# A change to a kernel

A Trainium2 kernel in raw Bass for eight cores. Each change is traced through the code before it is run; then its result is given, and at the end why.

## The inputs

From the reference program:

~~~python
kernel_name = 'mk_vit_tower_d1_tok_img256_r4_15c676'
~~~

The reference program's inputs, by name, type and shape, before any split over the cores:

~~~text
x: float32 [32, 64, 64, 64]
L0_tok_ln_q_w: float32 [64]
L0_tok_ln_q_b: float32 [64]
L0_tok_Wq: float32 [64, 64]
L0_tok_ln_kv_w: float32 [64]
L0_tok_ln_kv_b: float32 [64]
L0_tok_Wkv: float32 [128, 64]
L0_tok_proj_w: float32 [64, 64]
L0_tok_proj_b: float32 [64]
L0_attn_f_in_proj_w: float32 [256, 64]
L0_attn_f_in_proj_b: float32 [256]
L0_attn_f_x_proj_w: float32 [384, 128]
L0_attn_f_x_proj_b: float32 [384]
L0_attn_f_dt_bias: float32 [128]
L0_attn_f_A_log: float32 [128, 16]
L0_attn_f_D_skip: float32 [128]
L0_attn_f_out_proj_w: float32 [64, 128]
L0_attn_f_out_proj_b: float32 [64]
L0_attn_b_in_proj_w: float32 [256, 64]
L0_attn_b_in_proj_b: float32 [256]
L0_attn_b_x_proj_w: float32 [384, 128]
L0_attn_b_x_proj_b: float32 [384]
L0_attn_b_dt_bias: float32 [128]
L0_attn_b_A_log: float32 [128, 16]
L0_attn_b_D_skip: float32 [128]
L0_attn_b_out_proj_w: float32 [64, 128]
L0_attn_b_out_proj_b: float32 [64]
L0_attn_norm_w: float32 [64]
L0_attn_norm_b: float32 [64]
L0_attn_conv_w: float32 [64, 1, 3]
L0_attn_conv_b: float32 [64]
L0_ffn_gate_w: float32 [64, 16]
L0_ffn_gate_b: float32 [16]
L0_ffn_w1: float32 [16, 64, 128]
L0_ffn_w2: float32 [16, 64, 128]
L0_ffn_w3: float32 [16, 128, 64]
~~~

## The kernel

This version passes the check below. Parts that the changes do not touch are left out, as marked.

~~~python
from contextlib import contextmanager
import concourse.bass as bass
from concourse import mybir
F32 = mybir.dt.float32
F16 = mybir.dt.float16
BF16 = mybir.dt.bfloat16
ALU = mybir.AluOpType
ACT = mybir.ActivationFunctionType
AX = mybir.AxisListType
CORES = 8
BATCH, C, SIDE, STRIDE, HEADS = 32 // CORES, 64, 64, 4, 8
T = (SIDE // STRIDE) ** 2
N = STRIDE * STRIDE
PIX = N * T
HALVES = 2
STEPS = BATCH // HALVES
COLS = STEPS * T
DI, SN = 128, 16
SP = DI // HEADS
EXPERTS, HID = 16, 128
EPS = 1e-5
BANK = 512
CH = 2 * BANK
KCH = PIX // CH
RUNS = [("f", 0), ("f", 1), ("b", 0), ("b", 1)]
WIDE = HALVES * T
LANDINGS, DECAYS, STATES, HIDDENS, ACTS = 8, 8, 16, 4, 4
PAIRS = N // 2
PIECES = [(k, 2) for k in range(0, N - 2, 2)] + [(N - 2, 1), (N - 1, 1)]
PICKS = HALVES * T // 128
PE_AT = [
    {"skip": 0, "dtp": 1, "b": 2, "c": 2},
    {"skip": 1, "out": 0, "variance": 0, "xi": 1, "dtp": 2, "b": 3, "c": 3},
    {"skip": 1, "out": 0, "variance": 0, "xi": 1, "dtp": 2, "b": 3, "c": 3},
    {"skip": 1, "out": 0, "centre": 1, "variance": 1, "gate": 2, "turn": 4},
]
ACT_AT = [
# ... lines 38 to 62 stand in the diff
         ("lnq_w", 1), ("lnq_b", 1), ("lnkv_w", 1), ("lnkv_b", 1), ("proj_b", 1)]
for _d in "fb":
    PARTS += [(_d + "_win", 512), (_d + "_wx", 384), (_d + "_wo", 128 if _d == "f" else 64), (_d + "_alog", 16), (_d + "_bxi", 1),
              (_d + "_bz", 1), (_d + "_bdt", 1), (_d + "_dtb", 1), (_d + "_bB", 1), (_d + "_bC", 1),
              (_d + "_skip", 128), (_d + "_bo", 1)]
PARTS += [("norm_w", 1), ("norm_b", 1), ("conv_w", 3), ("conv_b", 1), ("gate", 32), ("gate_b", 16), ("rank", 16)]
AT, _n = {}, 0
for _name, _w in PARTS:
    AT[_name] = (_n, _w)
    _n += _w
PACKED = _n
EARLY = AT["f_win"][0]
class Core:
    def __init__(self, nc):
        self.nc = nc
        self.sems = {}
        self.weights_in = nc.alloc_semaphore("weights_in")
        self.out_written = nc.alloc_semaphore("out_written")
        self.pack = nc.alloc_sbuf_tensor("pack", [128, PACKED], F32)
        self.bsel = nc.alloc_sbuf_tensor("bsel", [128, 4 * 128], F16)
        self.rsel = nc.alloc_sbuf_tensor("rsel", [96, 4 * 128], BF16)
        self.psel = nc.alloc_sbuf_tensor("psel", [128, 4 * 128], BF16)
# ... lines 85 to 87 left out
        self.cols = nc.alloc_sbuf_tensor("cols", [128, 16], F32)
        self.neg_a = nc.alloc_sbuf_tensor("neg_a", [128, 2 * SP], F32)
        self.h = nc.alloc_sbuf_tensor("h", [128, COLS], F32)
        self.x = nc.alloc_sbuf_tensor("x_norm", [128, COLS], F32)
        self.wo_centred = nc.alloc_sbuf_tensor("wo_centred", [128, C], F32)
        self.w_raw = nc.alloc_sbuf_tensor("w_raw", [128, 2 * EXPERTS * HID], F32)
        self.ident = nc.alloc_sbuf_tensor("ident", [128, 128], F32)
        self.w3 = nc.alloc_sbuf_tensor("w3", [128, EXPERTS * C], F32)
        self.arena_words = 39200
        self.arena = nc.alloc_sbuf_tensor("arena", [128, self.arena_words], F32)
        self.psum = nc.alloc_psum_tensor("psum", [128, 8 * BANK], F32)
        self.used = 0
    def p(self, name, i=0, w=None):
        at, width = AT[name]
# ... lines 102 to 107 left out
    def stage(self):
        self.used, self.sems = 0, {}
# ... lines 110 to 113 left out
    def take(self, words, dtype=F32):
        at, self.used = self.used, self.used + words
        assert self.used <= self.arena_words, self.used
        view = self.arena[:, at:at + words]
        return view if dtype == F32 else view.bitcast(dtype)
    def bank(self, b, n=1):
        return self.psum[:, b * BANK:(b + n) * BANK]
def attention_and_tower(core, xin, params, bsel, rsel, psel, weights, out):
    nc, p, S = core.nc, core.p, core.sem
    xt = [core.take(PIX) for _ in range(STEPS)]
    scaled = core.take(3 * 128)
    xsq = core.take(PIX)
    kq = core.take(PIX)
    mean_t = core.take(8 * T)
    v = [core.take(PIX) for _ in range(STEPS)]
    rf, rf_sq, q_musq, q_rstd, q, av_sum = (core.take(T) for _ in range(6))
    musq = core.take(CH)
    rstd = [core.take(CH) for _ in range(2)]
    prob = [core.take(CH) for _ in range(STEPS)]
    gain = core.take(CH)
    hi = core.take(CH // 2, F16)
    prob16 = core.take(CH // 2, F16)
    top, den, rden = (core.take(TQ) for _ in range(3))
    slot = [core.bank(0, 2), core.bank(2, 2)]
    rows = core.bank(4, 2)
    small = core.bank(6)
    qb = core.bank(7)
    folds, fold_cols, late_folds = core.bank(4), core.bank(5), qb[:, T:]
    fold_out = small[:, 0:1]
    core.used = 0
    t = Tower(core)
    tower_sem = lambda name: core.sem("tower_" + name)
    q_bias, o_bias = core.cols[:, 0:1], core.cols[:, 2:3]
# ... lines 147 to 158 left out
        at = slot_uses.index((kind, s, c)) - 2
        return None if at < 0 else (S(slot_freed[slot_uses[at][0]]), KCH * slot_uses[at][1] + slot_uses[at][2] + 1)
    def chunk(c):
        return slice(c * CH, (c + 1) * CH)
    with nc.Block() as block:
        @block.sync
        def _(sp):
            def load_pixels(s):
                for c in range(KCH):
                    sp.dma_start(xt[s][:, chunk(c)], xin[s][:, chunk(c)]).then_inc(S(f"x_in{s}_{c}"), 16)
# ... lines 169 to 175 left out
            for kept, source in zip((core.w_raw, core.ident, core.w3), weights):
                sp.dma_start(kept[:, :], source).then_inc(core.weights_in, 16)
            tower_sync(sp, core, t, tower_sem, out)
        @block.gpsimd
        def _(pool):
            def mean(s, par):
                for c in range(KCH):
                    pool.wait_ge(S(f"x_in{s}_{c}"), 16)
                pool.wait_ge(S("rf_sum"), s)
                x = xt[par]
                pool.tensor_tensor(mean_t, x[:, 0:8 * T], x[:, 8 * T:16 * T], ALU.add).then_inc(S("mean_part"), 1)
                for i, n in enumerate((4, 2)):
                    pool.wait_ge(S("mean_part"), 3 * s + i - 2)
                    pool.tensor_tensor(mean_t[:, 0:n * T], mean_t[:, 0:n * T], mean_t[:, n * T:2 * n * T], ALU.add)\
# ... lines 190 to 193 left out
                pool.tensor_tensor(rf, mean_t[:, 0:T], mean_t[:, T:2 * T], ALU.add).then_inc(S("rf_sum"), 1)
            def weigh_prob(s):
                pool.wait_ge(S("s_exp"), s + 1)
                pool.tensor_tensor(gain, prob[s], rstd[s], ALU.mult).then_inc(S("gain"), 1)
                pool.wait_ge(S("gain"), s + 1)
                pool.wait_ge(S("inv_den"), s + 1)
                pool.tensor_tensor(by_n(prob[s]), by_n(gain), bcast_n(rden, N), ALU.mult).then_inc(S("prob"), 1)
            def halve_early(s, c):
                pool.wait_ge(S("av"), KCH * s + c + 1)
                early = by_n(v[s])[:, :, c * TQ:(c + 1) * TQ]
                pool.tensor_tensor(early[:, 0:8], early[:, 0:8], early[:, 8:16], ALU.add).then_inc(S("av_half"), 1)
# ... lines 205 to 213 left out
        def _(act):
            def pre_x(s, c):
                if s > 0 and c == 0:
                    act.wait_ge(S("sum_x2"), s)
                act.wait_ge(S(f"x_in{s}_{c}"), 16)
                act.activation(xsq[:, chunk(c)], xt[s][:, chunk(c)], ACT.Square).then_inc(S("x_sq"), 1)
            def pre_rf(s):
                act.wait_ge(S("rf_sum"), s + 1)
                act.activation(rf_sq, rf, ACT.Square, scale=1.0 / N).then_inc(S("rf_sq"), 1)
            def base(s):
                act.wait_ge(S("bias_o"), 1)
                act.activation(core.h[:, bass.ds(s * T, T)], rf, ACT.Identity, bias=o_bias, scale=1.0 / N)\
                   .then_inc(S("h_base"), 1)
            def pre_q_square(s):
                act.wait_ge(S("q_stats"), s + 1)
                act.activation(q_musq, small[:, 0:T], ACT.Square, scale=1.0 / N).then_inc(S("q_musq"), 1)
            def pre_q_rstd(s):
# ... lines 231 to 233 left out
                act.activation(q_rstd, q_rstd, ACT.Exp, scale=-0.5).then_inc(S("q_rstd"), 1)
            def pre_x_square(s):
# ... lines 236 to 238 left out
                act.activation(musq, rows, ACT.Square).then_inc(S("x_musq"), 1)
            def pre_x_rstd(s, par):
# ... lines 241 to 243 left out
                act.activation(rstd[par], rstd[par], ACT.Exp, scale=-0.5).then_inc(S("x_rstd"), 1)
            def v_out(s, c):
                act.wait_ge(S("v_mm"), KCH * s + c + 1)
                act.activation(v[s][:, c * CH:(c + 1) * CH], slot_of("v", s, c), ACT.Copy).then_inc(S("v_out"), 1)
# ... lines 248 to 250 left out
            def prob_high(s):
# ... lines 252 to 254 left out
                act.activation(hi, prob[s], ACT.Copy).then_inc(S("prob_hi"), 1)
# ... lines 256 to 285 left out
            act.activation(core.neg_a[:, 0:SP], p("f_alog"), ACT.Exp)
            act.activation(core.neg_a[:, SP:2 * SP], p("b_alog"), ACT.Exp).then_inc(S("a_exp"), 1)
# ... lines 288 to 304 left out
        def _(dve):
            def mean_first(c):
# ... lines 307 to 311 left out
                dve.tensor_tensor(mean_t[:, 0:CH], xt[0][:, chunk(0)] if c == 1 else mean_t[:, 0:CH],
                                  xt[0][:, chunk(c)], ALU.add).then_inc(S("mean_first"), 1)
            def mean_last():
                dve.wait_ge(S("mean_first"), KCH - 1)
                dve.tensor_tensor(mean_t[:, 0:2 * T], mean_t[:, 0:2 * T], mean_t[:, 2 * T:4 * T], ALU.add)\
                   .then_inc(S("mean_first"), 1)
                dve.wait_ge(S("mean_first"), KCH)
                dve.tensor_tensor(rf, mean_t[:, 0:T], mean_t[:, T:2 * T], ALU.add).then_inc(S("rf_sum"), 1)
            def scale_weights():
                dve.wait_ge(S("params_in"), 16)
                dve.tensor_scalar(scaled[:, 0:128], p("wq"), p("lnq_w"), None, ALU.mult)
                dve.tensor_scalar(scaled[:, 128:256], p("wk"), p("lnkv_w"), None, ALU.mult)
                dve.tensor_scalar(scaled[:, 256:384], p("wv"), p("lnkv_w"), None, ALU.mult).then_inc(S("fold_scaled"), 1)
            def fold():
# ... lines 326 to 329 left out
                dve.tensor_copy(core.cols[:, 1:2], fold_cols[:, 1:2])
                dve.tensor_scalar(core.cols[:, 0:1], fold_cols[:, 0:1], C ** -0.5, None, ALU.mult).then_inc(S("folded"), 1)
            def fold_out_bias():
                dve.wait_ge(S("bias_o_mm"), 1)
                dve.tensor_tensor(core.cols[:, 2:3], fold_out, p("proj_b"), ALU.add).then_inc(S("bias_o"), 1)
            def fold_late():
                dve.wait_ge(S("late_params_in"), 64)
                for i, d in enumerate("fb"):
                    dve.tensor_tensor(core.cols[:, 3 + i:4 + i], p(d + "_bdt"), p(d + "_dtb"), ALU.add)
                dve.wait_ge(S("late_fold_mm"), 1)
                dve.tensor_copy(core.wo_centred[:, :], late_folds[:, 0:C])
                dve.tensor_copy(core.cols[:, 5:6], late_folds[:, C:C + 1])
                dve.tensor_tensor(core.cols[:, 6:7], late_folds[:, C + 1:C + 2], p("b_bxi"), ALU.add)
                dve.tensor_tensor(core.cols[:, 7:8], late_folds[:, C + 2:C + 3], p("b_bz"), ALU.add)
                dve.tensor_scalar(p("b_win"), p("b_win"), p("norm_w"), None, ALU.mult)
                dve.wait_ge(S("a_exp"), 1)
                dve.tensor_scalar(core.neg_a[:, :], core.neg_a[:, :], -1.0, None, ALU.mult).then_inc(S("folded"), 1)
            def pre_q_var(s):
                dve.wait_ge(S("q_musq"), s + 1)
                dve.tensor_tensor(q_rstd, small[:, T:2 * T], q_musq, ALU.subtract).then_inc(S("q_var"), 1)
            def pre_q(s):
                dve.wait_ge(S("q_rstd"), s + 1)
                dve.wait_ge(S("q_mm"), s + 1)
                dve.tensor_tensor(qb[:, 0:T], qb[:, 0:T], q_rstd, ALU.mult).then_inc(S("q_scaled"), 1)
            def pre_x(s, par):
                dve.wait_ge(S("sum_x2"), s + 1)
                dve.wait_ge(S("x_musq"), s + 1)
                dve.tensor_tensor(rstd[par], rows, musq, ALU.subtract).then_inc(S("x_var"), 1)
            def weigh_k(s, c):
# ... lines 359 to 363 left out
                dve.tensor_tensor(kq[:, c * CH:(c + 1) * CH].rearrange("p (n t) -> p n t", t=T),
                                  slot_of("k", s, c).rearrange("p (n t) -> p n t", t=T), bcast_n(q, CH // T), ALU.mult)\
                   .then_inc(S("kq"), 1)
            def split_prob(s):
# ... lines 368 to 370 left out
                dve.scalar_tensor_tensor(prob16, hi, p("dup"), prob[s], ALU.mult, ALU.add).then_inc(S("prob16"), 1)
            def weigh_v(s, c):
# ... lines 373 to 376 left out
                dve.tensor_tensor(quarter, by_n(slot_of("p", s, c)), quarter, ALU.mult).then_inc(S("av"), 1)
            def halve_v(s, i):
# ... lines 379 to 382 left out
                dve.tensor_tensor(av_sum if i == 3 else w[:, 0:n], w[:, 0:n], w[:, n:2 * n], ALU.add)\
                   .then_inc(S("av_sum" if i == 3 else "av_part"), 1)
            def halve_first(s):
                dve.wait_ge(S("av"), KCH * (s + 1))
                late = by_n(v[s])[:, :, EARLY_HALVES[s] * TQ:T]
                dve.tensor_tensor(late[:, 0:8], late[:, 0:8], late[:, 8:16], ALU.add).then_inc(S("av_part"), 1)
                dve.wait_ge(S("av_half"), sum(EARLY_HALVES[0:s + 1]))
            def finish(s):
                dve.wait_ge(S("o_mm"), s + 1)
                dve.wait_ge(S("h_base"), s + 1)
                cols = core.h[:, bass.ds(s * T, T)]
                dve.tensor_tensor(cols, qb[:, T:2 * T], cols, ALU.add).then_inc(S("h_out"), 1)
            def scale_scores(s):
                dve.wait_ge(S("scores"), s + 1)
                dve.wait_ge(S("x_rstd"), s + 1)
                dve.tensor_tensor(prob[s], rows, rstd[s], ALU.mult).then_inc(S("s_scaled"), 1)
            def centre_scores(s):
# ... lines 400 to 402 left out
                dve.tensor_tensor(by_n(prob[s]), by_n(prob[s]), bcast_n(top, N), ALU.subtract).then_inc(S("s_centred"), 1)
            def sum_exp(s):
                dve.wait_ge(S("s_exp"), s + 1)
                dve.tensor_reduce(den, prob[s].rearrange("p (n t) -> p t n", n=N), AX.X, ALU.add).then_inc(S("s_den"), 1)
# ... lines 407 to 466 left out
        def _(pe):
            def quarters(weights, source):
                for half in range(2):
                    for g in range(4):
                        view = by_n(source)[:, half * 8:half * 8 + 8, g * TQ:(g + 1) * TQ]
                        mm = pe.matmul(rows[32 * g:32 * g + 32, half * BANK:(half + 1) * BANK], weights, view,
                                       start=True, stop=True)
                return mm
# ... lines 475 to 481 left out
            def fold_out_bias():
                pe.wait_ge(S("q_var"), 1)
                pe.matmul(fold_out, p("proj"), core.cols[:, 1:2], start=True, stop=True).then_inc(S("bias_o_mm"), 1)
            def fold_late():
# ... lines 486 to 489 left out
                for i, at in ((1, 0), (2, 256)):
                    mm = pe.matmul(late_folds[:, C + i:C + i + 1], p("b_win", at, 128), p("norm_b"), start=True, stop=True)
                mm.then_inc(S("late_fold_mm"), 1)
# ... lines 493 to 503 left out
            def pre_sum(s, par):
                pe.wait_ge(S("folded"), 1)
                for c in range(KCH):
                    pe.wait_ge(S(f"x_in{s}_{c}"), 16)
# ... lines 508 to 514 left out
            def project(weights, source, dst):
                for b in range(2):
                    mm = pe.matmul(dst[:, b * BANK:(b + 1) * BANK], weights, source[:, b * BANK:(b + 1) * BANK],
                                   start=True, stop=True)
                return mm
            def project_k(s, c):
                if s == 0 and c == 0:
                    pe.wait_ge(S("folded"), 1)
                if s == 0:
                    pe.wait_ge(S(f"x_in{s}_{c}"), 16)
# ... lines 525 to 579 left out
            tower_first(1)
            tower_first(2)
            spread_prob(1, 0)
            spread_prob(1, 1)
            spread_prob(1, 2)
            tower_first(3)
            spread_prob(1, 3)
            tower_first(4)
            finish(1)
            tower_rest()
# ... lines 590 to 596 stand in the diff
        self.soft, self.dt, self.dx, self.rest = (take(WIDE) for _ in range(4))
        self.parts = [take(WIDE // 2, BF16) for _ in range(3)]
        self.rows = [take(4 * WIDE // 2, BF16)]
        self.landing = take(LANDINGS * WIDE)
        self.decay = take(DECAYS * WIDE)
        for pair in (self.xi, self.zs, self.bm, self.cm):
            pair.append(take(WIDE))
        self.rows.append(take(4 * WIDE // 2, BF16))
# ... lines 605 to 612 stand in the diff
        self.turned = [take(T) for _ in range(2)]
        self.act_h = [take(WIDE) for _ in range(ACTS)]
        self.hidden = [take(WIDE) for _ in range(HIDDENS)]
        self.dx_bank = core.bank(0, 4)
        self.dt_rows = [core.nc.dram_tensor(f"dt_rows{r}", (DI, WIDE), F32).ap() for r in range(len(RUNS))]
        self.y_bank = [core.bank(b) for b in (4, 5)]
        self.low_bank = core.bank(6)
        self.high_bank = core.bank(7)
        self.z_bank = [self.y_bank[1]] + [self.high_bank] * 3
        self.b_bank = [self.y_bank[0]] + [self.high_bank] * 3
        self.h1_bank = [core.bank(b) for b in (0, 1)]
        self.h2_bank = [core.bank(b) for b in (2, 3, 6, 7)]
        self.d_rows = [core.nc.dram_tensor(f"d_rows{j}", (EXPERTS, WIDE), F32).ap() for j in range(2)]
    def norm_banks(self, i):
        if i in (0, 1, 5):
            bank = {0: self.y_bank[0], 1: self.high_bank, 5: self.y_bank[1]}[i]
            return bank[:, 0:T], bank[:, T:2 * T]
        return self.low_bank[:, 0:T], self.high_bank[:, 0:T]
    def out_bank(self, r):
        return self.y_bank[1] if r == 3 else self.low_bank
    def route_banks(self, j):
        bank = self.y_bank[j]
        return bank[:, 0:PICKS * EXPERTS], bank[0:HALVES * EXPERTS, T:2 * T]
    def route_tiles(self, j):
        w = PICKS * EXPERTS
        bank = self.y_bank[j]
        score, key, sent = (bank[:, w * i:w * (i + 1)] for i in (1, 2, 3))
        top, weight, ratio = (bank[:, 3 * T // 2 + PICKS * i:3 * T // 2 + PICKS * (i + 1)] for i in range(3))
        return score, key, sent, top, weight, ratio
def half(view, j):
    return view[:, j * T:(j + 1) * T]
def wide(view, n, w):
    at = n * WIDE % view.shape[-1]
    return view[:, at:at + w * WIDE]
def by_seq(view):
    return view.rearrange("p (s t) -> p s t", t=T)
def tower_tensor(pe, core, t, S):
    p, x, h = core.p, core.x[:, :], core.h[:, :]
    def centre(i):
# ... lines 652 to 656 left out
        pe.matmul(t.norm_banks(i)[0], p("center"), half(h, j), start=True, stop=True).then_inc(S("centred"), 1)
    def variance(i):
# ... lines 659 to 661 left out
        pe.matmul(t.norm_banks(i)[1], p("mean"), t.square[i % 2], start=True, stop=True).then_inc(S("variance"), 1)
    def project_in(r, name):
        d, j = RUNS[r]
        pe.wait_ge(S("x_ready"), r + 1)
        if r == 1:
            pe.wait_ge(S("c_out"), 1)
        at, bank = {"xi": (0, t.low_bank), "z": (256, t.z_bank[r])}[name]
        for q in range(HALVES):
            mm = pe.matmul(bank[:, q * T:(q + 1) * T], p(d + "_win", at + 128 * q, 128), half(x, j), start=True, stop=True)
        mm.then_inc(S(f"{name}_mm"), 1)
    def project_xi(r, name):
        d, _ = RUNS[r]
        i, bank, freed = {"dtp": (0, t.low_bank, "xi"), "b": (1, t.b_bank[r], "z" if r else "xi"), "c": (2, t.low_bank, "dt_relu")}[name]
        pe.wait_ge(S(freed), r + 1)
        pe.matmul(bank, p(d + "_wx", 128 * i, 128), t.xi[r % 2], start=True, stop=True).then_inc(S(f"{name}_mm"), 1)
    def spread_dx(r, i):
        for k in (2 * i, 2 * i + 1):
            n = SP * r + k
# ... lines 680 to 684 left out
            if n >= 4:
                pe.wait_ge(S("scan"), n - 3)
            if k < 4:
                for part in range(3):
                    mm = pe.matmul(wide(t.dx_bank, n, 1), core.psel[:, 128 * k:128 * k + 128], t.parts[part],
                                   start=(part == 0), stop=(part == 2))
                mm.then_inc(S("dx_mm"), 1)
                continue
            pe.matmul(wide(t.dx_bank, n, 1), core.rsel[:, 128 * j:128 * j + 128],
                      t.rows[r % 2][0:96, m * WIDE:(m + 1) * WIDE], start=True, stop=True).then_inc(S("dx_mm"), 1)
    def skip(r):
        d, _ = RUNS[r]
# ... lines 697 to 700 left out
        if r >= 2:
            pe.wait_ge(S("gated"), r - 1)
        pe.matmul(t.y_bank[r % 2], p(d + "_skip"), t.xi[r % 2], start=True, stop=False)
    def sum_states(r, j, first=0, last=3):
        quad = 4 * r + j
        pe.wait_ge(S("ch"), SP * r + 4 * j + last + 1)
        for m in range(first, last + 1):
            mm = pe.matmul(t.y_bank[r % 2][32 * m:32 * m + 32, :], p("ysel", 32 * j, 32),
                           wide(t.state, 4 * quad + m, 1), start=False, stop=(j == 3))
        if last == 3:
            mm.then_inc(S("y_mm"), 1)
    def project_out(r):
        d, j = RUNS[r]
        pe.wait_ge(S("gated"), r + 1)
        if r < 3:
            pe.wait_ge(S("c_out"), min(r + 2, 4))
        weights = core.wo_centred[:, :] if d == "f" else p("b_wo")
        for q in range(HALVES):
            mm = pe.matmul(t.out_bank(r)[64 * q:64 * q + 64, 0:T], weights, t.gate[:, q * T:(q + 1) * T],
                           start=True, stop=True)
        mm.then_inc(S("centred" if d == "f" else "o_mm"), 1)
    def gate_logits(j):
        pe.wait_ge(S("x_ready"), 5 + j)
        for i in range(T // 128):
            mm = pe.matmul(t.route_banks(j)[0][:, 32 * i:32 * i + 32], x[:, j * T + 128 * i:j * T + 128 * i + 128],
# ... lines 726 to 731 stand in the diff
        mm.then_inc(S("turned"), 1)
# ... lines 733 to 750 stand in the diff
        if e == 0:
            pe.wait_ge(S("turned_out"), j + 1)
        for q in range(HALVES):
            mm = pe.matmul(t.y_bank[j][64 * q:64 * q + 64, 0:T], core.w3[:, 64 * e:64 * e + 64],
                           t.hidden[n % HIDDENS][:, q * T:(q + 1) * T], start=(e == 0), stop=(e == EXPERTS - 1))
        mm.then_inc(S("expert_mm"), 1)
    def first(k):
        if k == 0:
            centre(0)
        if k == 1:
            variance(0)
# ... lines 762 to 768 left out
    def rest():
        centre(1)
        variance(1)
# ... lines 772 to 774 left out
        for r in range(4):
# ... lines 776 to 783 left out
            for k in range(PAIRS):
# ... lines 785 to 792 left out
                if k == at.get("out"):
                    project_out(r - 1)
                if k == at.get("centre"):
                    centre(4)
                if k == at.get("variance"):
                    variance(r + 1)
                if k == at.get("gate"):
                    gate_logits(0)
                if k == at.get("turn"):
                    turn_dispatch(0)
                if k == at.get("xi"):
                    project_in(r + 1, "xi")
                    project_in(r + 1, "z")
                for name in ("dtp", "b", "c"):
                    if k == at.get(name):
                        project_xi(r + 1, name)
        for e in range(EXPERTS):
            expert_in(0, e)
            if e == PE_LAST["states"]:
                sum_states(3, 3, 0, 1)
                sum_states(3, 3, 2, 2)
            if e == PE_LAST["states"] + 1:
# ... lines 815 to 817 left out
            if e == PE_LAST["out"]:
                project_out(3)
            if e == PE_LAST["centre"]:
                centre(5)
            if e == PE_LAST["variance"]:
                variance(5)
            if e == PE_LAST["gate"]:
                gate_logits(1)
            if e == PE_LAST["turn"]:
                turn_dispatch(1)
        for e in range(EXPERTS):
            expert_in(1, e)
            expert_out(EXPERTS + e - LAG)
        for n in range(2 * EXPERTS - LAG, 2 * EXPERTS):
            expert_out(n)
    return first, rest
def tower_chain(engine, t, S):
    def add_dt(r):
        engine.wait_ge(S("dt_ln"), r + 1)
        engine.wait_ge(S("dt_relu"), r + 1)
        engine.tensor_tensor(t.dt, t.dt, t.soft, ALU.add).then_inc(S("dt"), 1)
    def times_xi(r):
# ... lines 840 to 843 left out
        engine.tensor_tensor(t.dx, t.dt, t.xi[r % 2], ALU.mult).then_inc(S("dx"), 1)
    def part_rest(r):
        engine.wait_ge(S("dx_part"), 3 * r + 1)
        engine.tensor_tensor(t.rest, t.dx, t.parts[0], ALU.subtract).then_inc(S("dx_rest"), 1)
    def part_low(r):
        engine.wait_ge(S("dx_part"), 3 * r + 2)
        engine.tensor_tensor(t.parts[2], t.rest, t.parts[1], ALU.subtract).then_inc(S("dx_part"), 1)
    return add_dt, times_xi, part_rest, part_low
def tower_scalar(act, core, t, S):
    p, x = core.p, core.x[:, :]
    def square(i):
        act.wait_ge(S("centred"), i + 1)
        if i >= 2:
            act.wait_ge(S("variance"), i - 1)
        bias = core.cols[:, 5:6] if i in (2, 3) else 0.0
        act.activation(t.square[i % 2], t.norm_banks(i)[0], ACT.Square, bias=bias).then_inc(S("squares"), 1)
    def inverse_root(i):
        act.wait_ge(S("variance"), i + 1)
        if i >= 2:
            act.wait_ge(S("x_ready"), i - 1)
        act.activation(t.rstd[i % 2], t.norm_banks(i)[1], ACT.Ln, bias=EPS).then_inc(S("rstd_ln"), 1)
        act.wait_ge(S("rstd_ln"), i + 1)
        act.activation(t.rstd[i % 2], t.rstd[i % 2], ACT.Exp, scale=-0.5).then_inc(S("rstd"), 1)
    def silu_xi(r):
        d, _ = RUNS[r]
# ... lines 869 to 872 left out
        act.activation(t.xi[r % 2], t.low_bank, ACT.Silu, bias=p("f_bxi") if d == "f" else core.cols[:, 6:7])\
           .then_inc(S("xi"), 1)
    def silu_z(r):
        d, _ = RUNS[r]
        act.wait_ge(S("z_mm"), r + 1)
        if r >= 2:
            act.wait_ge(S("gated"), r - 1)
        act.activation(t.zs[r % 2], t.z_bank[r], ACT.Silu, bias=p("f_bz") if d == "f" else core.cols[:, 7:8])\
           .then_inc(S("z"), 1)
    def softplus(r):
        b_dt = core.cols[:, 3:4] if RUNS[r][0] == "f" else core.cols[:, 4:5]
# ... lines 884 to 892 left out
        act.activation(t.soft, t.soft, ACT.Exp, scale=-1.0).then_inc(S("dt_exp"), 1)
        act.wait_ge(S("dt_exp"), r + 1)
        act.activation(t.soft, t.soft, ACT.Ln, bias=1.0).then_inc(S("dt_ln"), 1)
    def plain(r, name, out, bank):
        d, _ = RUNS[r]
# ... lines 898 to 900 left out
        act.activation(out, bank, ACT.Identity, bias=p(f"{d}_b{name.upper()}")).then_inc(S(f"{name}_out"), 1)
    def part_high(r):
        act.wait_ge(S("dx"), r + 1)
        if r >= 1:
            act.wait_ge(S("dx_rows"), 48 * r)
            act.wait_ge(S("dx_mm"), SP * (r - 1) + 4)
        act.activation(t.parts[0], t.dx, ACT.Copy).then_inc(S("dx_part"), 1)
    def part_middle(r):
        act.wait_ge(S("dx_rest"), r + 1)
        act.activation(t.parts[1], t.rest, ACT.Copy).then_inc(S("dx_part"), 1)
    def decay(r, i):
        for k in (2 * i, 2 * i + 1):
            n = SP * r + k
            if k % 2 == 0:
                act.wait_ge(S(f"dt_in{n % LANDINGS}"), 16 * (n // LANDINGS + 1))
            if n >= DECAYS:
                act.wait_ge(S("scan"), n - DECAYS + 1)
            if n == 0:
                act.wait_ge(S("starts"), 1)
            at = SP * (r // 2) + 4 * (k % 4) + k // 4
            act.activation(by_seq(wide(t.decay, n, 1))[:, :, 1:T], by_seq(wide(t.landing, n, 1))[:, :, 1:T], ACT.Exp,
                           scale=core.neg_a[:, at:at + 1]).then_inc(S("decay"), 1)
    def gelu():
        act.preload_act_table_set("gelu_and_others")
# ... lines 925 to 938 stand in the diff
    def dispatch_out(j):
        act.wait_ge(S("turned"), j + 1)
        act.activation(t.turned[j][0:HALVES * EXPERTS, :], t.route_banks(j)[1], ACT.Copy).then_inc(S("turned_out"), 1)
    def silu_hidden(n):
        act.wait_ge(S("h1_mm"), n + 1)
        if n >= ACTS:
            act.wait_ge(S("hidden"), n - ACTS + 1)
        act.activation(t.act_h[n % ACTS], t.h1_bank[n % 2], ACT.Silu).then_inc(S("h1_act"), 1)
    def split(r):
        if r == 0:
            part_high(r)
        plain(r, "b", t.bm[r % 2], t.b_bank[r])
        if r > 0:
# ... lines 952 to 961 stand in the diff
        if k == 1:
            inverse_root(0)
        if k == 2:
            act.preload_act_table_set("silu_and_others")
            silu_xi(0)
            act.preload_act_table_set("natural_log_exp_and_others")
        if k == 3:
            softplus(0)
            split(0)
            square(1)
            inverse_root(1)
    def rest():
        for r in range(4):
            for k in range(PAIRS):
                decay(r, k)
                at = ACT_AT[r]
                if k == at.get("square"):
                    square(r + 1)
                if k == at.get("root"):
                    inverse_root(r + 1)
                if k == at.get("silu"):
                    act.preload_act_table_set("silu_and_others")
                    if r == 0:
                        silu_z(0)
                    silu_xi(r + 1)
                    silu_z(r + 1)
                    act.preload_act_table_set("natural_log_exp_and_others")
                if k == at.get("softplus"):
# ... lines 990 to 1002 stand in the diff
            if e == ACT_LAST["square"]:
                square(5)
            if e == ACT_LAST["root"]:
# ... lines 1006 to 1013 stand in the diff
                dispatch_out(1)
        for e in range(EXPERTS):
            silu_hidden(EXPERTS + e)
    return first, rest
def tower_gpsimd(pool, core, t, S):
    add_dt, times_xi, part_rest, part_low = tower_chain(pool, t, S)
    def times_c(r, k, w):
        n = SP * r + k
        pool.wait_ge(S("scan"), n + w)
        if k == 0:
# ... lines 1024 to 1033 stand in the diff
    def weigh_act(n):
        pair = n // 2
        if n % EXPERTS == 0:
            pool.wait_ge(S("d_first"), 16 * (n // EXPERTS + 1))
        else:
            pool.wait_ge(S(f"d_in{pair % 4}"), 16 * (pair // 4 + 1))
        pool.wait_ge(S("h1_act"), n + 1)
        part = t.act_h[n % ACTS]
        pool.tensor_tensor(part, part, wide(t.landing, n, 1), ALU.mult).then_inc(S("act_d"), 1)
    pool.wait_ge(core.sem("h_out"), 1)
    pool.memset(by_seq(t.decay)[:, :, 0:1], 0.0).then_inc(S("starts"), 1)
    for r in range(4):
        at = POOL_AT[r]
        for i, (k, w) in enumerate(PIECES):
            times_c(r, k, w)
            if i == at.get("dt"):
                add_dt(r + 1)
                times_xi(r + 1)
            if i == at.get("rest"):
                part_rest(r + 1)
            if i == at.get("low"):
# ... lines 1055 to 1062 stand in the diff
    add_dt, times_xi, part_rest, part_low = tower_chain(dve, t, S)
    p, x, h = core.p, core.x[:, :], core.h[:, :]
    def scale(i):
        dve.wait_ge(S("rstd"), i + 1)
        j = i % 2
        out, bias = half(x, j), 0.0
        if i in (2, 3):
            out, bias = half(x, j)[:, ::-1], core.cols[:, 5:6]
        dve.scalar_tensor_tensor(out, t.norm_banks(i)[0], bias, t.rstd[i % 2], ALU.add, ALU.mult)\
           .then_inc(S("x_ready"), 1)
    def inject(r, i):
        n = SP * r + 2 * i
# ... lines 1075 to 1077 left out
        pair = wide(t.dx_bank, n, 2).rearrange("p (k c) -> p k c", c=WIDE)
        dve.tensor_tensor(pair, pair, t.bm[r % 2].unsqueeze(1).to_broadcast([128, 2, WIDE]), ALU.mult).then_inc(S("inject"), 2)
    def scan(r, k, w):
        n = SP * r + k
# ... lines 1082 to 1085 left out
        dve.tensor_tensor_scan(wide(t.state, n, w), wide(t.decay, n, w), wide(t.dx_bank, n, w), 0.0, ALU.mult, ALU.add)\
           .then_inc(S("scan"), w)
    def gated(r):
# ... lines 1089 to 1092 left out
        dve.tensor_tensor(t.gate, t.y_bank[r % 2], t.zs[r % 2], ALU.mult).then_inc(S("gated"), 1)
    def convolve():
        dve.wait_ge(S("x_ready"), 2)
        dve.tensor_scalar(t.conv, x, p("conv_w", 1, 1), None, ALU.mult).then_inc(S("conv"), 1)
        dve.wait_ge(S("conv"), 1)
        after, before = by_seq(t.conv)[:, :, 1:T], by_seq(t.conv)[:, :, 0:T - 1]
        dve.scalar_tensor_tensor(after, by_seq(x)[:, :, 0:T - 1], p("conv_w", 0, 1), after, ALU.mult, ALU.add)\
           .then_inc(S("conv"), 1)
        dve.wait_ge(S("conv"), 2)
        dve.scalar_tensor_tensor(before, by_seq(x)[:, :, 1:T], p("conv_w", 2, 1), before, ALU.mult, ALU.add)\
           .then_inc(S("conv"), 1)
    def add_backward(r):
        j = r - 2
        dve.wait_ge(S("o_mm"), j + 1)
# ... lines 1107 to 1119 stand in the diff
    def mark(instruction):
        picks[0] += 1
        instruction.then_inc(S("route"), 1)
    def rows(view):
        return view.rearrange("p (w e) -> p w e", e=EXPERTS)
    def spread(view):
        return view.unsqueeze(2).to_broadcast([128, PICKS, EXPERTS])
    def const(view):
        return view.unsqueeze(1).to_broadcast([128, PICKS, EXPERTS])
    def logits(j):
        dve.wait_ge(S("logits_mm"), j + 1)
        mark(dve.tensor_tensor(rows(t.route_tiles(j)[0]), rows(t.route_banks(j)[0]), const(p("gate_b")), ALU.add))
    def pick_top(j, best, hot):
        score, key = t.route_tiles(j)[0:2]
        after()
        mark(dve.tensor_reduce(best, rows(score), AX.X, ALU.max))
        after()
        mark(dve.tensor_tensor(rows(key), rows(score), spread(best), ALU.is_equal))
        after()
        mark(dve.tensor_tensor(rows(key), rows(key), const(p("rank")), ALU.mult))
        after()
        mark(dve.tensor_reduce(t.pick, rows(key), AX.X, ALU.max))
        after()
        mark(dve.tensor_tensor(rows(hot), rows(key), spread(t.pick), ALU.is_equal))
    def pick_first(j):
        score, _, _, top, _, _ = t.route_tiles(j)
        pick_top(j, t.top, t.first)
        mark(dve.tensor_reduce(top, rows(score), AX.X, ALU.max))
    def pick_second(j):
        score, _, _, top, _, _ = t.route_tiles(j)
        after()
        mark(dve.scalar_tensor_tensor(score, t.first, -3e38, score, ALU.mult, ALU.add))
        pick_top(j, t.second_top, t.second)
        after()
        dve.tensor_tensor(t.gap, t.second_top, top, ALU.subtract).then_inc(S("gap"), 1)
    def weigh(j):
        _, _, sent, _, weight, ratio = t.route_tiles(j)
        dve.wait_ge(S("ratio"), j + 1)
        mark(dve.tensor_scalar(weight, t.gap, -0.5, 0.5, ALU.mult, ALU.add))
        mark(dve.tensor_scalar(ratio, t.gap, 0.5, 0.5, ALU.mult, ALU.add))
        after()
        mark(dve.tensor_tensor(rows(sent), rows(t.first), spread(weight), ALU.mult))
        after()
        mark(dve.tensor_tensor(rows(t.second), rows(t.second), spread(ratio), ALU.mult))
    def sum_dispatch(j):
        sent = t.route_tiles(j)[2]
        after()
        if j:
            dve.wait_ge(S("turned"), j)
        dve.tensor_tensor(t.dispatch, sent, t.second, ALU.add).then_inc(S("dispatch"), 1)
    def gate_hidden(n):
        dve.wait_ge(S("h2_mm"), n + 1)
        dve.wait_ge(S("act_d"), n + 1)
        if n >= HIDDENS:
            dve.wait_ge(S("expert_mm"), n - HIDDENS + 1)
        dve.tensor_tensor(t.hidden[n % HIDDENS], t.h2_bank[n % 4], t.act_h[n % ACTS], ALU.mult).then_inc(S("hidden"), 1)
    def add_experts(j):
        dve.wait_ge(S("expert_mm"), EXPERTS * (j + 1))
        dve.tensor_tensor(half(h, j), t.y_bank[j][:, 0:T], half(h, j), ALU.add).then_inc(S("y_added"), 1)
    def first(k):
        if k == 0:
            scale(0)
        if k == 1:
            add_dt(0)
            times_xi(0)
        if k == 2:
            part_rest(0)
        if k == 3:
            part_low(0)
    def rest():
        scale(1)
        convolve()
        for r in range(4):
            at = DVE_AT[r]
            for k in range(PAIRS):
                inject(r, k)
                if k == at.get("gated"):
                    gated(r - 1)
                if k == at.get("scale"):
                    scale(r + 1)
                if k == at.get("second"):
                    pick_second(0)
                for piece, w in PIECES:
                    if piece // 2 == k:
                        scan(r, piece, w)
                if k == at.get("add"):
                    add_backward(2)
                if k == at.get("logits"):
                    logits(0)
                    pick_first(0)
# ... lines 1210 to 1217 stand in the diff
            if e == DVE_LAST["add"]:
                add_backward(3)
            if e == DVE_LAST["scale"]:
                scale(5)
            if e == DVE_LAST["logits"]:
                logits(1)
                pick_first(1)
            if e == DVE_LAST["second"]:
                pick_second(1)
# ... lines 1227 to 1234 stand in the diff
            if e == LAG + 1:
                add_experts(0)
        add_experts(1)
    return first, rest
def tower_sync(sp, core, t, S, out):
    def save_dt(r):
        sp.wait_ge(S("dt"), r + 1)
        sp.dma_start(t.dt_rows[r], t.dt).then_inc(S("dt_saved"), 16)
    def land_dt(r, i):
        n = SP * r + 2 * i
# ... lines 1245 to 1249 left out
        heads = t.dt_rows[r][32 * j:32 * j + 32, :].rearrange("(h m) c -> h (m c)", m=4)[:, m * WIDE:(m + 2) * WIDE]
        sp.dma_start(wide(t.landing, n, 2), heads.unsqueeze(0).to_broadcast([SN, HEADS, 2 * WIDE]))\
          .then_inc(S(f"dt_in{n % LANDINGS}"), 16)
    def stack_dx(r):
        if r >= 2:
            sp.wait_ge(S("dx_mm"), SP * (r - 1))
        for i in range(3):
            sp.wait_ge(S("dx_part"), 3 * r + i + 1)
            sp.dma_start(t.rows[r % 2][32 * i:32 * i + 32, :].rearrange("r (m c) -> r m c", m=4), t.parts[i])\
# ... lines 1259 to 1266 left out
    def save_d(j):
        sp.wait_ge(S("turned_out"), j + 1)
        sp.dma_start(t.d_rows[j].rearrange("e (q t) -> q e t", q=HALVES), t.turned[j][0:HALVES * EXPERTS, :])\
          .then_inc(S("d_saved"), 16)
    def land_d(j, i):
        pair = EXPERTS // 2 * j + i
        if i == 0:
            sp.wait_ge(S("d_saved"), 16 * (j + 1))
        if pair == 0:
            sp.wait_ge(S("decay"), SP * 4)
        if pair >= 4:
            sp.wait_ge(S("act_d"), 2 * (pair - 4) + 2)
        if i == 0:
            for e, landed in ((0, "d_first"), (1, f"d_in{pair % 4}")):
                sp.dma_start(wide(t.landing, 2 * pair + e, 1), t.d_rows[j][e:e + 1, :].to_broadcast([128, WIDE]))\
# ... lines 1282 to 1285 left out
        sp.dma_start(wide(t.landing, 2 * pair, 2), flat.unsqueeze(0).to_broadcast([128, 2 * WIDE]))\
          .then_inc(S(f"d_in{pair % 4}"), 16)
    for j in range(2):
        save_d(j)
        for i in range(EXPERTS // 2):
            land_d(j, i)
    for j in range(2):
        sp.wait_ge(S("y_added"), j + 1)
        sp.dma_start(half(out, j), half(core.h[:, :], j)).then_inc(core.out_written, 16)
    sp.wait_ge(core.out_written, 32)
def program(nc, xin, params, bsel, rsel, psel, ident, wmoe, w3, out):
    core = Core(nc)
    with core.stage():
        attention_and_tower(core, xin, params, bsel, rsel, psel, (wmoe, ident, w3), out)
def kernel(**inputs):
# ... lines 1301 to 1303 left out
    I = {k: np.asarray(v) for k, v in inputs.items()}
# ... lines 1305 to 1326 left out
    def ph(w):
        return w.reshape((HEADS, SP) + w.shape[1:]).swapaxes(0, 1).reshape((DI,) + w.shape[1:])
# ... lines 1329 to 1340 left out
    for d in "fb":
        a = {k[len("L0_attn_f_"):]: v for k, v in I.items() if k.startswith(f"L0_attn_{d}_")}
# ... lines 1343 to 1346 left out
        rows = np.concatenate([xd(xp[:DI]), nh(xp[DI:2 * DI]), nh(xp[2 * DI:])])
        pieces |= {d + "_win": np.concatenate([top(xi_w), bottom(xi_w), top(z_w), bottom(z_w)], 1),
                   d + "_wx": xd(rows.T), d + "_wo": np.concatenate([ph(a["out_proj_w"].T).T] * 2) if d == "f" else ph(a["out_proj_w"].T),
                   d + "_alog": a["A_log"].reshape(HEADS, SP, SN).transpose(2, 0, 1).reshape(SN * HEADS, SP),
# ... lines 1351 to 1355 left out
    pieces |= {"norm_w": both(I["L0_attn_norm_w"]), "norm_b": both(I["L0_attn_norm_b"]),
               "conv_w": np.concatenate([conv, conv]), "conv_b": both(I["L0_attn_conv_b"]),
               "gate": diag(I["L0_ffn_gate_w"]), "gate_b": np.tile(I["L0_ffn_gate_b"].reshape(1, -1), (128, 1)),
               "rank": np.tile(np.arange(EXPERTS, 0, -1).astype(f32).reshape(1, -1), (128, 1))}
    params = np.concatenate([pieces[name] for name, _ in PARTS], 1).astype(f32)
    x = I["x"].reshape(CORES, HALVES, STEPS, C, T // 16, STRIDE, 16, STRIDE)
# ... lines 1362 to 1364 left out
    arrays = {"xin": x[0], "params": params,
# ... lines 1366 to 1368 left out
              "w3": np.ascontiguousarray(I["L0_ffn_w3"].transpose(1, 0, 2).reshape(HID, -1))}
# ... lines 1370 to 1376 left out
    got = got.reshape(CORES, HALVES, C, STEPS, T).transpose(0, 1, 3, 4, 2)
    return got.reshape(CORES * BATCH, T, C)
~~~

## The check

Each version is built for the chip and then run in the instruction-level simulator with its race detector on. The run must end, and the outputs must be finite and agree with the reference within bounds. A version can fail by a data race, a semaphore race, a deadlock, NaN or inf, wrong values, a read of memory that it has not written, or a refusal by the build. The simulator fills memory that was never written with NaN and refuses most reads of bytes that still belong to an earlier tile.

## Change 1, to the kernel above

~~~diff
--- before.py
+++ after.py
@@ -38,25 +38,25 @@
     {"silu": 2, "softplus": 3, "parts": 5},
     {"square": 3, "root": 3, "silu": 3, "softplus": 4, "parts": 6},
     {"square": 3, "root": 3, "silu": 3, "softplus": 4, "parts": 6},
-    {"high_weights": (0, 1, 2, 3), "square": 4, "root": 4},
+    {"square": 4, "root": 4},
 ]
 DVE_AT = [
     {},
     {"gated": 1, "scale": 2},
     {"gated": 1, "scale": 2},
-    {"gated": 1, "add": 1, "scale": 3, "logits": 3, "second": 4, "weights": 4, "tokens": 5},
+    {"gated": 1, "add": 1, "scale": 3, "logits": 3, "second": 4, "weights": 4},
 ]
 POOL_AT = [
     {"dt": 2, "rest": 3, "low": 4},
     {"dt": 2, "rest": 3, "low": 4, "conv": 0},
     {"dt": 2, "rest": 3, "low": 4},
-    {"low_weights": (0, 1, 2, 3)},
+    {},
 ]
 PE_LAST = {"states": 0, "out": 1, "centre": 2, "variance": 3, "gate": 5, "turn": 9}
-ACT_LAST = {"square": 2, "root": 3, "tokens": 6, "ratio": 7, "dispatch": 9}
+ACT_LAST = {"square": 2, "root": 3, "ratio": 7, "dispatch": 9}
 LAG = 3
 EARLY_HALVES = (3, 2)
-DVE_LAST = {"gated": 0, "add": 1, "scale": 4, "logits": 4, "second": 5, "weights": 7, "tokens": 9}
+DVE_LAST = {"gated": 0, "add": 1, "scale": 4, "logits": 4, "second": 5, "weights": 7}
 TQ = T // 4
 PARTS = [("mean", 128), ("sum_c", 32), ("sum_d", 32), ("center", 128), ("ysel", 128), ("dup", 1),
          ("wq", 128), ("wk", 128), ("wv", 128), ("proj", 128),
@@ -590,7 +590,6 @@
 class Tower:
     def __init__(self, core):
         take = core.take
-        self.w_high, self.w_low = (take(EXPERTS * HID, F16) for _ in range(2))
         self.square = [take(T) for _ in range(2)]
         self.rstd = [take(T) for _ in range(2)]
         self.xi, self.zs, self.bm, self.cm = ([take(WIDE)] for _ in range(4))
@@ -605,8 +604,6 @@
         self.conv = take(COLS)
         self.gate = take(WIDE)
         self.state = take(STATES * WIDE)
-        self.x16_high = take(T // 2, F16)
-        self.tokens = [take(WIDE // 2, F16) for _ in range(2)]
         self.first, self.second = (take(PICKS * EXPERTS) for _ in range(2))
         self.top, self.pick, self.second_top, self.gap = (take(PICKS) for _ in range(4))
         self.dispatch = take(PICKS * EXPERTS)
@@ -726,6 +723,8 @@
                            p("gate"), start=True, stop=True)
         mm.then_inc(S("logits_mm"), 1)
     def turn_dispatch(j):
+        if j == 0:
+            pe.wait_ge(core.weights_in, 48)
         pe.wait_ge(S("dispatch"), j + 1)
         for i in range(T // 128):
             mm = pe.transpose(t.route_banks(j)[1][:, 128 * i:128 * i + 128], t.dispatch[:, 32 * i:32 * i + 32], core.ident[:, :])
@@ -733,18 +732,23 @@
     def expert_in(j, e):
         n = EXPERTS * j + e
         if e == 0:
-            pe.wait_ge(S("tokens"), 3 * j + 3)
+            pe.wait_ge(S("x_ready"), 5 + j)
         if n == 0:
-            pe.wait_ge(S("w_split"), len(POOL_AT[3]["low_weights"]))
-            pe.wait_ge(S("scan"), SP * 4 - 2)
-        for which, bank, name, used in ((0, t.h1_bank, "h1_mm", "h1_act"), (1, t.h2_bank, "h2_mm", "hidden")):
+            pe.wait_ge(core.weights_in, 48)
+            pe.wait_ge(S("scan"), SP * 4)
+        if n >= 2:
+            pe.wait_ge(S("h1_act"), n - 1)
+        if n >= 4:
+            pe.wait_ge(S("hidden"), n - 3)
+        banks = (t.h1_bank[n % 2], t.h2_bank[n % 4])
+        for which, q in ((0, 0), (1, 1), (0, 1), (1, 0)):
             at = (which * EXPERTS + e) * HID
-            if n == 0 and which == 1:
-                pe.wait_ge(S("scan"), SP * 4)
-            if n >= len(bank):
-                pe.wait_ge(S(used), n - len(bank) + 1)
-            pe.matmul(bank[n % len(bank)], t.w_high[:, at:at + HID], t.tokens[j], start=True, stop=False)
-            pe.matmul(bank[n % len(bank)], t.w_low[:, at:at + HID], t.tokens[j], start=False, stop=True).then_inc(S(name), 1)
+            side = slice(64 * q, 64 * q + 64)
+            mm = pe.matmul(banks[which][:, q * T:(q + 1) * T], core.w_raw[side, at:at + HID], x[side, j * T:(j + 1) * T],
+                           start=True, stop=True)
+            if (which, q) == (0, 1):
+                mm.then_inc(S("h1_mm"), 1)
+        mm.then_inc(S("h2_mm"), 1)
     def expert_out(n):
         j, e = divmod(n, EXPERTS)
         pe.wait_ge(S("hidden"), n + 1)
@@ -925,14 +929,6 @@
         act.wait_ge(S("conv"), 3)
         act.activation(t.conv, t.conv, ACT.Gelu, bias=p("conv_b")).then_inc(S("conv_gelu"), 1)
         act.preload_act_table_set("natural_log_exp_and_others")
-    def tokens_high(j):
-        act.wait_ge(S("x_ready"), 5 + j)
-        if j:
-            act.wait_ge(S("tokens"), 3)
-        act.activation(t.x16_high, half(x, j), ACT.Copy).then_inc(S("x16_high"), 1)
-        for q in range(HALVES):
-            act.activation(t.tokens[j][0:64, q * T:(q + 1) * T], x[64 * q:64 * q + 64, j * T:(j + 1) * T], ACT.Copy)\
-               .then_inc(S("tokens"), 1)
     def ratio_tanh(j):
         act.wait_ge(S("gap"), j + 1)
         act.activation(t.gap, t.gap, ACT.Tanh, scale=0.5).then_inc(S("ratio"), 1)
@@ -952,10 +948,6 @@
             part_high(r)
         plain(r, "c", t.cm[r % 2], t.low_bank)
         part_middle(r)
-    def high_weights(i, n):
-        cols = slice(i * 2 * EXPERTS * HID // n, (i + 1) * 2 * EXPERTS * HID // n)
-        act.wait_ge(core.weights_in, 48)
-        act.activation(t.w_high[:, cols], core.w_raw[:, cols], ACT.Copy).then_inc(S("w_high"), 1)
     def first(k):
         if k == 0:
             square(0)
@@ -990,13 +982,10 @@
                     softplus(r + 1)
                 if k == at.get("parts"):
                     split(r + 1)
-                if k in at.get("high_weights", ()):
-                    high_weights(k, len(at["high_weights"]))
             if r == 0:
                 gelu()
         act.preload_act_table_set("silu_and_others")
         ratio_tanh(0)
-        tokens_high(0)
         dispatch_out(0)
         for e in range(EXPERTS):
             silu_hidden(e)
@@ -1006,8 +995,6 @@
                 act.preload_act_table_set("natural_log_exp_and_others")
                 inverse_root(5)
                 act.preload_act_table_set("silu_and_others")
-            if e == ACT_LAST["tokens"]:
-                tokens_high(1)
             if e == ACT_LAST["ratio"]:
                 ratio_tanh(1)
             if e == ACT_LAST["dispatch"]:
@@ -1024,10 +1011,6 @@
             pool.wait_ge(S("c_out"), r + 1)
         part = wide(t.state, n, w).rearrange("p (k c) -> p k c", c=WIDE)
         pool.tensor_tensor(part, part, t.cm[r % 2].unsqueeze(1).to_broadcast([128, w, WIDE]), ALU.mult).then_inc(S("ch"), w)
-    def low_weights(i, n):
-        cols = slice(i * 2 * EXPERTS * HID // n, (i + 1) * 2 * EXPERTS * HID // n)
-        pool.wait_ge(S("w_high"), i + 1)
-        pool.tensor_tensor(t.w_low[:, cols], core.w_raw[:, cols], t.w_high[:, cols], ALU.subtract).then_inc(S("w_split"), 1)
     def add_conv():
         pool.wait_ge(S("conv_gelu"), 1)
         pool.tensor_tensor(core.h[:, :], core.h[:, :], t.conv, ALU.add).then_inc(S("conv_added"), 1)
@@ -1055,8 +1038,6 @@
                 part_low(r + 1)
             if i == at.get("conv"):
                 add_conv()
-            if i in at.get("low_weights", ()):
-                low_weights(i, len(at["low_weights"]))
     for n in range(2 * EXPERTS):
         weigh_act(n)
 def tower_vector(dve, core, t, S):
@@ -1107,13 +1088,6 @@
         dve.wait_ge(S("conv_added"), 1)
         dve.scalar_tensor_tensor(half(h, j), t.out_bank(r)[:, 0:T][:, ::-1], p("b_bo"), half(h, j), ALU.add, ALU.add)\
            .then_inc(S("h_out"), 1)
-    def tokens_low(j):
-        dve.wait_ge(S("x16_high"), j + 1)
-        for q in range(HALVES):
-            rows = slice(64 * q, 64 * q + 64)
-            low = dve.tensor_tensor(t.tokens[j][64:128, q * T:(q + 1) * T], x[rows, j * T:(j + 1) * T],
-                                    t.x16_high[rows, :], ALU.subtract)
-        low.then_inc(S("tokens"), 1)
     picks = [0]
     def after():
         dve.wait_ge(S("route"), picks[0])
@@ -1210,8 +1184,6 @@
                 if k == at.get("weights"):
                     weigh(0)
                     sum_dispatch(0)
-                if k == at.get("tokens"):
-                    tokens_low(0)
         for e in range(EXPERTS):
             if e == DVE_LAST["gated"]:
                 gated(3)
@@ -1227,8 +1199,6 @@
             if e == DVE_LAST["weights"]:
                 weigh(1)
                 sum_dispatch(1)
-            if e == DVE_LAST["tokens"]:
-                tokens_low(1)
             gate_hidden(e)
         for e in range(EXPERTS):
             gate_hidden(EXPERTS + e)
~~~

### Trace

1. Hunks, in order.
 - Tables: `high_weights`, `low_weights` and `tokens` entries are dropped. `DVE_LAST` and `ACT_LAST` otherwise keep their numbers.
 - `Tower.__init__`: `w_high`, `w_low` (2048 words each), `x16_high` and `tokens` go, so every later arena offset moves.
 - `turn_dispatch`: new `weights_in` wait for j = 0.
 - `expert_in`: four fp32 matmuls with 64 contraction rows each, reading `core.w_raw` and `x`; waits rearranged; `h1_mm` and `h2_mm` increments moved.
 - ACT, Pool, DVE: split functions and their calls are removed, with semaphores `w_high`, `w_split`, `x16_high`, `tokens`.

2. Do the new operands compute the same product? Before, `tokens[j]` held high parts of x in partitions 0-63 and low parts in 64-127, both for the same 64 channels, against the whole `w_high`. That is only right if `w_raw` holds the expert weights twice, in 0-63 and 64-127. Now q = 0 uses partitions 0-63 and q = 1 uses 64-127, each with x of that half. For n = 0, which = 0, columns are 0:128; for e = 15, which = 1, `at` = 31*128 = 3968, ending at 4096, the width of `w_raw`. Output is `[128, 256]` at column 0 or 256 of a 512-column bank. Both operands are fp32 with equal start partitions (0 or 64), output partition 0. Legal, and the same values at better precision.

3. Can the two row tiles meet in one bank? Order is (0,0), (1,1), (0,1), (1,0): h1 from rows 0-63, h2 from 64-127, h1 from 64-127, h2 from 0-63. The Trainium skill's PSUM page warns that different row tiles writing one bank together collide, possibly giving wrong sums without an error. Here (0,1) shares rows with (1,1), which started after (0,0), and all four have equal length, so (0,1) cannot stream while (0,0) does. (1,0) starts after (0,1) starts, hence after (1,1) has streamed. The next expert begins with the other h1 bank. The order separates the tiles.

4. Are the bits safe? Each matmul has `start=True, stop=True` and nothing accumulates. The second half clears the bits of the bank but leaves the first half's data. No fault.

5. Do the increments cover both halves? `h1_mm` sits on (0,1) and `h2_mm` on (1,0). The Trainium skill's TensorE page states that matmuls complete in program order, so (0,0) and (1,1) are finished too. One increment per expert: 32 each, matching `n + 1`.

6. Bank reuse. n = 2 waits `h1_act` ≥ 1, that is `silu_hidden(0)`; n = 4 waits `hidden` ≥ 1, `gate_hidden(0)`; n = 31 waits 30 and 28. These equal the old `n - len + 1`. First use of banks 0-3 waits `scan` ≥ 64, all four runs. Banks 6 and 7 at n = 2 and 3: `scale(4)` reads `low_bank`, and ACT's root reads `high_bank` before `scale(4)`; `x_ready` ≥ 5 covers both. `out_bank(3)` is bank 5. Closed.

7. Who writes x? `scale(4)` writes half 0 as the fifth `x_ready`, `scale(5)` half 1 as the sixth. `5 + j` gives 5 and 6. `w_raw`, `ident` and `w3` come from three loads of 16, total 48. The removed ACT wait had also covered `ident` for the transpose; `turn_dispatch` now waits 48 itself, before `expert_in` and any `w3` use.

8. Can the earlier `hidden` wait cause a cycle? `turn_dispatch(0)` needs `dispatch` 1, DVE needs `ratio` 1, ACT gives it after its last decay, n = 63, needing `scan` ≥ 56. DVE at k = 4 has reached 48 + 10 = 58 before `weigh(0)`. Later, PE at e = 5 waits `h1_act` 4 and `hidden` 2; DVE stops at e = 4 on `logits_mm` 2 with `hidden` = 4. At e = 7 DVE holds `hidden` = 7 while ACT needs `h1_mm` 8; `expert_in(0,7)` needs only 4. `turn_dispatch(1)` at e = 9 then needs `dispatch` 2, issued at DVE e = 7. No cycle. The lines of the first `expert_out` calls are left out; their count is unchanged.

9. Offsets: the tower overlays attention memory. Attention: `xt` 0-8192, `scaled` to 8576, `xsq` to 12672, `kq` to 16768, `mean_t` to 18816, `v` to 27008, `rf` to 27264. New tower: `square`/`rstd` 0-1024, xi/zs/bm/cm to 3072, soft/dt/dx/rest to 5120, parts to 5888, rows to 6912, landing to 11008, decay to 15104, second set to 17152, rows to 18176, conv to 18688, gate to 19200, state to 27392. The small tiles, `turned`, `act_h` and `hidden` end near 32200, well below 39200.

10. Does a tower write hit live attention data? `square[0]` now lies in `xt[0]`, whose readers feed step 0; `centred` follows `h_out` 1, behind them. The old `square` lay in `xt[1]` chunk 0, and old xi, soft, dt in chunks 1 and 3, so the PE had finished with those by then. New dx and rest (4096-5120) are written later than old `square`. Landing now covers `xt[1]` tail, `scaled` and `xsq`; it follows `dt_saved`, behind old `dt` and `soft`, which already overwrote chunk 3, while old `dx` overwrote `scaled`. `xsq` was consumed before the step 1 scores.

11. Decay covers the `xsq` tail and `kq`. Pool's memset sits behind `weigh_prob(1)`, which waits `s_exp` 2, so scores have been read. State covers `v` and `rf`; DVE writes it after its attention work, whose `finish(1)` waits `h_base` 2 (reader of `rf`) and whose halving waits `av_half`. The exact DVE ending is left out, but the old state also covered part of `v[1]` and `rf`. No live buffer is hit.

12. Removed blocks elsewhere: ACT's `dispatch_out(0)` keeps its `turned` wait; Pool's `weigh_act` keeps `h1_act` and `d_in`. Nobody printed still waits on a deleted semaphore.

13. Weighing: no certain fault is found. The riskiest access is the pair of row tiles into one bank, closed by the loop order `((0, 0), (1, 1), (0, 1), (1, 0))`; next is the arena shift, closed by step 10. Forecast: the version ends and agrees with the reference.

Verdict before the run: it passes the check (chance of passing: 83 in 100).

### Result

The version failed with a data race.

~~~text
PsumBankConflict: PSUM bank conflict (core 0): PE WRITE(psum) and the earlier PE WRITE(psum) both use PSUM bank 0, partitions 0-31, and nothing orders them: the earlier instruction is PE instruction #321 and engine PE is only synchronized with PE instructions through #316. PSUM collision: two Tensor Engine matmuls from different row tiles (stationary operands at SBUF partitions 0 and 64, tiling mode 64x128) write the same PSUM bank quadrant (partitions 0-127 and 0-127) without ordering. The PE array runs different row tiles of one tiling mode concurrently; on trn2 this is NRT error 1004 (PSUM_COLLISION) at 4 or more fp32 columns per matmul and silently wrong sums at 1-2 columns.
Prior Instruction I-2061 :  PE Matmult wait:S[tower_scan]>=64 out=[dt.float32@psum_set:[[4096, 128], [1, 256]]] in=[dt.float32@x_norm_set:[[512, 64], [1, 256]], dt.float32@w_raw_set:[[4096, 64], [1, 128]]] start_tensor_calc=True stop_tensor_calc=True tile_size=(64, 128) tile_position=(0, 0) 
Current Instruction I-2063 :  PE Matmult out=[dt.float32@psum_set+256:[[4096, 128], [1, 256]]] in=[dt.float32@x_norm_set+32768:[[512, 64], [1, 256]], dt.float32@w_raw_set+262144:[[4096, 64], [1, 128]]] start_tensor_calc=True stop_tensor_calc=True tile_size=(64, 128) tile_position=(64, 0)  update:S[tower_h1_mm]++1
~~~

## Trying a fix

Step 3 of the trace met this hazard and wrongly took issue order for separation. Instruction I-2061 is the pair (0, 0) of `expert_in(0, 0)`: rows 0-63 into columns 0-255 of bank 0. I-2063 is (0, 1): rows 64-127 into columns 256-511 of that bank. Only (1, 1) stands between them. The earlier write is #321, while PE is ordered with itself only through #316. Every expert repeats this, and (1, 1) followed by (1, 0) repeats it in the h2 bank. The new order line `((0, 0), (1, 1), (0, 1), (1, 0))` has no wait in it. A repair that keeps these banks needs completion before the row tiles swap banks. One increment on (1, 1), awaited before (0, 1), covers both banks, since matmuls complete in order. Later experts are covered by `h1_act` and `hidden`. No other printed matmul slices its contraction rows.

~~~diff
--- before.py
+++ after.py
@@ -745,6 +745,10 @@
             at = (which * EXPERTS + e) * HID
             side = slice(64 * q, 64 * q + 64)
+            if (which, q) == (0, 1):
+                pe.wait_ge(S("h_tiles"), n + 1)
             mm = pe.matmul(banks[which][:, q * T:(q + 1) * T], core.w_raw[side, at:at + HID], x[side, j * T:(j + 1) * T],
                            start=True, stop=True)
+            if (which, q) == (1, 1):
+                mm.then_inc(S("h_tiles"), 1)
             if (which, q) == (0, 1):
                 mm.then_inc(S("h1_mm"), 1)
~~~

Each expert adds one to `h_tiles` and PE then waits for `n + 1`, so both first writes are complete before either bank changes row tile. The awaited matmul is already issued, so no cycle arises, and `h1_mm` and `h2_mm` keep 32 increments each. One semaphore comes after four were removed. What remains is a later fault that the stop hid, in the arena overlay or the expert phase; the counts recounted there leave it unlikely. Chance of passing: 88 in 100.

The patched version passed the check.

The run confirms that a completion wait between the pairs satisfies the check; the patched version was not run on a chip. The patch cures the fault and keeps the change's fp32 products. It gives up overlap between the second pair and the first in each expert. Separate banks per row tile in `expert_in` would also keep the tiles apart, but the readers of `h1_bank` and `h2_bank` would have to change with it. "No other printed matmul slices its contraction rows" is false: `spread_dx` reads `t.rows[r % 2][0:96, ...]`, though without a second row tile.

## Why change 1 failed

The Trainium skill's PSUM page gives the deciding rule: different row tiles may not access one bank at the same time, and software must synchronize them. Disjoint columns do not help. Before the change, both matmuls into a bank contracted all 128 partitions, so no second row tile existed and queue order sufficed. A chip is exposed too, with 256 columns per matmul; whether this exact interleaving overlaps on silicon was not run.

The trace in hindsight. Step 3 raised the right question and closed it wrongly: "(0,1) cannot stream while (0,0) does." It took issue order, equal length and rows shared with (1,1) as proof that (0,0) had drained. Matmuls start and complete in program order, but that does not keep their writes apart: matmuls of different row groups can start about 4 ns apart, while the array's drain takes about 128 cycles. The claim that (1,0) starts "after (1,1) has streamed" closed the h2 bank by the same reasoning. The patched version replaces both inferences with a semaphore wait.

Step 13 named the right riskiest access but rested on step 3. Step 4's point about the bits does not bear on the collision, and step 6's readers of banks 6 and 7 are indeed covered.

To carry over. When a full-height matmul is split into contractions over different row tiles of one tiling mode, such as partitions 0-63 and 64-127, check that the row tiles write different PSUM banks or quadrants, or that a wait for the earlier one's completion or an explicit drain stands before the later one; program order and disjoint columns do not suffice.
